# A change to a kernel

A Trainium2 kernel in raw Bass. Each change is traced through the code before it is run; then its result is given, and at the end why.

## The inputs

From the reference program:

~~~python
kernel_name = 'mk_prb_d1_jaxref_r8_455eb1'
~~~

The reference program's inputs, by name, type and shape:

~~~text
L0_attn_hidden_states: float32 [1, 1024, 512]
L0_attn_in_proj_w: float32 [18560, 512]
L0_attn_conv_w: float32 [10240, 1, 4]
L0_attn_conv_b: float32 [10240]
L0_attn_dt_bias: float32 [128]
L0_attn_A_log: float32 [128]
L0_attn_D: float32 [128]
L0_attn_norm_w: float32 [8192]
L0_attn_out_proj_w: float32 [512, 8192]
L0_ffn_c1_w: float32 [16, 512]
L0_ffn_c2_w: float32 [1792, 16]
L0_ffn_w1: float32 [1792, 512]
L0_ffn_w2t: float32 [1792, 512]
~~~

## The kernel

This version passes the check below. Parts that the changes do not touch are left out, as marked.

~~~python
from contextlib import ExitStack
import concourse.bass as bass
from concourse import mybir
F32 = mybir.dt.float32
BF16 = mybir.dt.bfloat16
F32R = mybir.dt.float32r
ALU = mybir.AluOpType
ACT = mybir.ActivationFunctionType
AX = mybir.AxisListType
P = 128
L = 1024
HID = 512
KT = HID // P
NH = 128
HD = 64
DIN = NH * HD
G = 8
N = 128
CW = 4
HG = NH // G
GC = HG * HD
XT = GC // P
WT = XT + 2
HALVES = 2
TH = L // HALVES
CH = TH // P
NT = L // P
# ... lines 28 to 30 left out
NB = INTER // BLK
# ... lines 32 to 37 left out
PARTS = 3
PAIRS = P // 2
SEG = PAIRS + PARTS * HG
ROWS = SEG + PARTS
FAR = -1.0e30
# ... lines 43 to 52 stand in the diff
    return ap.unsqueeze(axis).broadcast_to(shape)
def build(nc, hidden, wp, wdt, cw, cb, dt_bias, a_log, d_skip, norm_w, wout, c1, c2, w1, w2, out):
    sets = ExitStack()
    with sets:
        def sb(ctx, name, shape, dt=F32):
            return ctx.enter_context(nc.sbuf_tensor(name, shape, dt))
        def pb(ctx, name, shape, dt=F32):
            return ctx.enter_context(nc.psum_tensor(name, shape, dt))
# ... lines 61 to 67 stand in the diff
        acc = sb(sets, "acc", [P, CH, HID])
        xnp = sb(sets, "xnp", [P, HALVES, 2, KT, TH], F32R)
# ... lines 70 to 89 stand in the diff
        xnz = sb(ctx, "xnz", [P, KT, TH])
        xn1 = sb(ctx, "xn1", [P, KT, TH])
        w1s = sb(ctx, "w1s", [P, KT, INTER])
        w2s = sb(ctx, "w2s", [P, FT, HID])
        c1s = sb(ctx, "c1s", [P, KT, RANK])
        c2s = sb(ctx, "c2s", [RANK, INTER])
        wdts = sb(ctx, "wdts", [P, KT, NH])
        dtb = sb(ctx, "dtb", [P, NH])
        aneg = sb(ctx, "aneg", [P, NH])
        stats = sb(ctx, "stats", [P, NT, 6])
        mv = sb(ctx, "mv", [P, NT, 2])
        rstd = sb(ctx, "rstd", [P, NT])
        xn = sb(ctx, "xn", [P, 2, HID])
        tT = sb(ctx, "tT", [RANK, L])
# ... lines 104 to 106 left out
        hm = sb(ctx, "hm", [P, INTER])
        hmT = sb(ctx, "hmT", [P, FT, P])
        v = sb(ctx, "v", [P, NT, NH])
        av = sb(ctx, "av", [P, NT, NH])
# ... lines 111 to 117 stand in the diff
        s_w = {k: sem(f"p_w_{k}") for k in ("w1", "w2a", "w2b", "c", "dt")}
        s_spill = sem("p_spill")
        s_const = sem("p_const")
        s_bn = sem("p_bn")
# ... lines 122 to 130 left out
        s_cs = sem("p_cs")
        s_csm = sem("p_csm")
        s_csT = sem("p_csT")
# ... lines 134 to 142 left out
        s_o = sem("p_o")
        s_add = sem("p_add")
        s_pool = sem("p_pool")
# ... lines 146 to 153 stand in the diff
            return (xnz if t < CH else xn1)[:, :, (t % CH) * P:(t % CH + 1) * P]
        block = ctx.enter_context(nc.Block())
        @block.sync
        def _(sp):
            for t in range(NT):
                sp.dma_start(residual(t), hidden[t * P:(t + 1) * P, :]).then_inc(s_hid[t], 16)
            sp.dma_start(wdts[:], wdt).then_inc(s_w["dt"], 16)
            sp.dma_start(dtb[:], bc(dt_bias, 0, [P, NH])).then_inc(s_w["dt"], 16)
            sp.dma_start(aneg[:], bc(a_log, 0, [P, NH])).then_inc(s_w["dt"], 16)
            sp.dma_start(c1s[:], c1).then_inc(s_w["c"], 16)
            sp.dma_start(c2s[:], c2).then_inc(s_w["c"], 16)
# ... lines 165 to 171 stand in the diff
            sp.dma_start(nws[:], norm_w).then_inc(d_const, 16)
            for e in range(2):
# ... lines 174 to 180 stand in the diff
                sp.wait_ge(s_tab, 4 * (half + 1))
                sp.dma_start(tab_dram[half].rearrange("g p f -> p g f"),
                             tabs[:].rearrange("p g a c h -> p g (a c h)")).then_inc(s_spill, 16)
                sp.wait_ge(s_spill, 16 * (2 + (half + 1)))
            sp.wait_ge(s_add, NT)
            sp.dma_start(rest_dram, rest[:].rearrange("p c n -> p (c n)")).then_inc(s_spill, 16)
            sp.wait_ge(s_spill, 16 * (3 + HALVES))
        @block.gpsimd
        def _(pool):
            pool.memset(ident[:], 0.0).then_inc(s_pool, 1)
            pool.memset(upper[:], 1.0).then_inc(s_pool, 1)
            pool.memset(epsc[:], EPS).then_inc(s_const, 1)
            pool.wait_ge(s_pool, 2)
            pool.affine_select(out=ident[:], in_=ident[:], compare_op=ALU.not_equal, fill=1.0, base=0,
                               pattern=[[-1, P]], channel_multiplier=1).then_inc(s_const, 1)
            pool.affine_select(out=upper[:, 0, :], in_=upper[:, 0, :], compare_op=ALU.is_ge, fill=0.0, base=0,
                               pattern=[[1, P]], channel_multiplier=-1).then_inc(s_const, 1)
            pool.iota(ramp[:], pattern=[[-1, BLK]], base=BLK, channel_multiplier=0,
                      allow_small_or_imprecise_dtypes=True).then_inc(s_const, 1)
            for half in range(HALVES):
# ... lines 201 to 208 stand in the diff
                pool.tensor_copy(csb[:, m], flat).then_inc(s_seg, 1)
# ... lines 210 to 215 stand in the diff
            act.wait_ge(s_bn, 2 * NT)
            act.activation(rstd[:], mv[:, :, 1], ACT.Sqrt, bias=epsc[:, 0:1]).then_inc(s_std, 1)
            for t in range(NT):
                act.wait_ge(s_xt, t + 1)
                act.activation(normed(t),
                               banks[t % 2][:, 0:HID].rearrange("p (k c) -> p k c", k=KT),
                               ACT.Copy).then_inc(s_xnT, 1)
            for half in range(HALVES):
                act.wait_ge(s_xnT, CH * (half + 1))
                act.activation(xnp[:, half, 0], (xn1 if half else xnz)[:], ACT.Copy).then_inc(s_part, 1)
            act.wait_ge(s_w["dt"], 48)
            act.activation(aneg[:], aneg[:], ACT.Exp).then_inc(s_dact, 1)
            act.wait_ge(s_sp, 1)
            act.activation(av[:], av[:], ACT.Exp).then_inc(s_dact, 1)
            act.wait_ge(s_sp, 2)
            act.activation(tot[:], tot[:], ACT.Ln).then_inc(s_dact, 1)
            for half in range(2):
                act.wait_ge(s_r, half + 1)
                act.activation(tT[:, half * 512:(half + 1) * 512], banks[3][0:RANK, half * 512:(half + 1) * 512],
                               ACT.Copy).then_inc(s_rc, 1)
            for half in range(HALVES):
                act.wait_ge(s_csm, NT + half + 1)
# ... lines 238 to 246 stand in the diff
                if half:
                    act.wait_ge(s_spill, 16 * (2 + half))
                for k, src in ((1, av), (2, tot)):
                    act.activation(tabs[:, :, k].rearrange("p g c h -> p c g h"),
                                   src[:, c0:c1_, :].rearrange("p c (g h) -> p c g h", g=G),
                                   ACT.Exp).then_inc(s_tab, 1)
            tables(0)
            for t in range(NT):
                for n, b in enumerate((1, 0)):
# ... lines 256 to 258 left out
                    act.activation(hmT[:, 7 * b:7 * b + 7, :],
                                   banks[b][:, 0:7 * P].rearrange("p (f c) -> p f c", f=7),
                                   ACT.Copy).then_inc(s_htc, 1)
# ... lines 262 to 264 left out
        def _(dve):
            for t in range(NT):
# ... lines 267 to 273 left out
            for t in range(NT):
                if t >= 2:
                    dve.wait_ge(s_xt, t - 1)
                dve.tensor_scalar(xn[:, t % 2, :], residual(t), mv[:, t, 0:1], rstd[:, t:t + 1],
                                  ALU.subtract, ALU.mult).then_inc(s_xn, 1)
            dve.wait_ge(s_w["dt"], 48)
            for half in range(2):
                dve.wait_ge(s_dtm, half + 1)
                dve.tensor_tensor(v[:, half * CH:(half + 1) * CH, :],
                                  high[:, half * 512:(half + 1) * 512].rearrange("p (t h) -> p t h", t=CH),
                                  bc(dtb[:], 1, [P, CH, NH]), ALU.add).then_inc(s_v, 1)
# ... lines 285 to 290 left out
            dve.tensor_scalar(cs[:], tot[:], 1.0, None, ALU.subtract).then_inc(s_sp, 1)
            dve.wait_ge(s_sp, 2)
            dve.tensor_scalar(dt[:], cs[:], 0.0, None, ALU.is_equal).then_inc(s_v, 1)
            dve.wait_ge(s_v, 4)
            dve.tensor_tensor(cs[:], cs[:], dt[:], ALU.add).then_inc(s_v, 1)
            dve.wait_ge(s_v, 5)
            dve.reciprocal(cs[:], cs[:]).then_inc(s_v, 1)
# ... lines 298 to 302 left out
            dve.tensor_tensor(tot[:], tot[:], cs[:], ALU.mult).then_inc(s_v, 1)
# ... lines 304 to 307 left out
            dve.scalar_tensor_tensor(out=v[:], in0=dt[:], scalar=-1.0, in1=bc(aneg[:], 1, [P, NT, NH]),
                                     op0=ALU.mult, op1=ALU.mult).then_inc(s_sp, 1)
            for t in range(NT):
                dve.wait_ge(s_csm, t + 1)
                dve.tensor_copy(cs[:, t, :], banks[t % 2][:, 0:P]).then_inc(s_cs, 1)
                dve.tensor_copy(tot[:, t, :], banks[t % 2][:, P:2 * P]).then_inc(s_cs, 1)
                dve.wait_ge(s_cs, 3 * t + 2)
                dve.tensor_tensor(av[:, t, :], tot[:, t, :], cs[:, t, :], ALU.subtract).then_inc(s_cs, 1)
            dve.wait_ge(s_cs, 3 * NT)
            dve.tensor_scalar(av[:], av[:], 0.0, None, ALU.min).then_inc(s_cs, 1)
            def tables(half):
                c0, c1_ = half * CH, (half + 1) * CH
                dt_half = dt[:, c0:c1_, :].rearrange("p c (g h) -> p c g h", g=G)
                if half:
                    dve.wait_ge(s_spill, 16 * (2 + half))
# ... lines 323 to 328 left out
            for t in range(NT):
                inter = [banks[b][:].rearrange("p (a c) -> p a c", a=2)[:, :, 0:FN] for b in range(2)]
                dve.wait_ge(s_in, 2 * (t + 1))
                for b in range(2):
                    for a in range(2):
                        part = slice((2 * b + a) * (NB // 4), (2 * b + a + 1) * (NB // 4))
                        last = dve.tensor_reduce(mx[:, 0, part], inter[b][:, a].rearrange("p (n e) -> p n e", e=BLK),
# ... lines 336 to 338 left out
                for b in range(2):
                    for a in range(2):
                        part = slice((2 * b + a) * (NB // 4), (2 * b + a + 1) * (NB // 4))
                        last = dve.tensor_tensor(sel[:, part, :], inter[b][:, a].rearrange("p (n e) -> p n e", e=BLK),
                                                 bc(mx[:, 0, part], 2, [P, NB // 4, BLK]), ALU.is_equal)
                last.then_inc(s_m, 1)
                dve.wait_ge(s_m, 5 * t + 2)
                dve.tensor_tensor(sel[:], sel[:], bc(ramp[:], 1, [P, NB, BLK]), ALU.mult).then_inc(s_m, 1)
# ... lines 347 to 349 left out
                dve.tensor_tensor(sel[:], sel[:], bc(mx[:, 1, :], 2, [P, NB, BLK]), ALU.is_equal).then_inc(s_m, 1)
                dve.wait_ge(s_m, 5 * t + 5)
                for n, b in enumerate((1, 0)):
                    dve.wait_ge(s_h, 2 * t + n + 1)
                    hp = banks[2 + b][:].rearrange("p (a c) -> p a c", a=2)[:, :, 0:FN]
                    cols = slice(b * 2 * FN, (b + 1) * 2 * FN)
# ... lines 356 to 362 left out
                dve.wait_ge(s_xn, NT)
                dve.tensor_tensor(residual(t), banks[2][:, 0:HID], residual(t), ALU.add).then_inc(s_add, 1)
        @block.tensor
        def _(pe):
            pe.wait_ge(s_const, 4)
            for t in range(NT):
# ... lines 369 to 371 left out
                for k in range(KT):
                    last = pe.transpose(banks[t % 2][:, k * P:(k + 1) * P], xn[:, t % 2, k * P:(k + 1) * P], ident[:])
                last.then_inc(s_xt, 1)
            pe.wait_ge(s_w["dt"], 48)
            for half in range(2):
                pe.wait_ge(s_xnT, CH * (half + 1))
                for c in range(CH):
                    t = half * CH + c
                    for k in range(KT):
                        last = pe.matmul(high[:, t * P:(t + 1) * P], normed(t)[:, k, :], wdts[:, k, :],
                                         start=k == 0, stop=k == KT - 1)
                last.then_inc(s_dtm, 1)
            pe.wait_ge(s_w["c"], 32)
            for half in range(2):
                for k in range(KT):
                    last = pe.matmul(banks[3][0:RANK, half * 512:(half + 1) * 512], c1s[:, k, :],
                                     (xn1 if half else xnz)[:, k, :], start=k == 0, stop=k == KT - 1)
                last.then_inc(s_r, 1)
            def inner(t):
                for b in (1, 0):
                    for f in (3, 2) if b else (1, 0):
                        if t and f == 0:
                            pe.wait_ge(s_add, t)
                        for k in range(KT):
                            last = pe.matmul(banks[2 + f // 2][:, (f % 2) * 512:(f % 2) * 512 + FN],
                                             normed(t)[:, k, :], w1s[:, k, f * FN:(f + 1) * FN],
                                             start=k == 0, stop=k == KT - 1)
                    last.then_inc(s_h, 1)
            def gate(t, b):
                for f in (2 * b, 2 * b + 1):
                    last = pe.matmul(banks[b][:, (f % 2) * 512:(f % 2) * 512 + FN], tT[:, t * P:(t + 1) * P],
# ... lines 403 to 409 left out
            for t in range(NT):
                if t >= 2:
                    pe.wait_ge(s_cs, 3 * (t - 1))
                for a in range(2):
                    last = pe.matmul(banks[t % 2][:, a * P:(a + 1) * P], upper[:, a, :], v[:, t, :],
                                     start=True, stop=True)
                last.then_inc(s_csm, 1)
            pe.wait_ge(s_cs, 3 * NT)
            for half in range(HALVES):
                for c in range(CH):
# ... lines 420 to 426 stand in the diff
                if t:
                    inner(t)
                for n, b in enumerate((1, 0)):
                    pe.wait_ge(s_hm, 2 * t + n + 1)
                    for f in range(7):
                        last = pe.transpose(banks[b][:, f * P:(f + 1) * P], hm[:, (7 * b + f) * P:(7 * b + f + 1) * P],
                                            ident[:])
                    last.then_inc(s_ht, 1)
                for n, b in enumerate((1, 0)):
                    pe.wait_ge(s_htc, 2 * t + n + 1)
                    if t + 1 < NT:
                        gate(t + 1, b)
                    pe.wait_ge(s_w["w2b" if b else "w2a"], 16)
                    for f in range(7 * b, 7 * b + 7):
# ... lines 441 to 447 stand in the diff
        gT = [sb(ctx, f"gT{p}", [P, XT, TH]) for p in range(2)]
        wxp = sb(ctx, "wxp", [P, 2, 2, KT, P], F32R)
        wos = sb(ctx, "wos", [P, XT, HID])
# ... lines 451 to 458 stand in the diff
        xdec = sb(ctx, "xdec", [P, GC])
        ecs = sb(ctx, "ecs", [P, 2, XT, P])
        ya = sb(ctx, "ya", [P, XT, P])
        ysq = sb(ctx, "ysq", [P, XT, P])
# ... lines 463 to 467 left out
        rn = sb(ctx, "rn", [P, 2])
        d_cs, d_state_in, d_spill = (sem(x) for x in ("d_cs", "d_state_in", "d_spill"))
        d_wo = [sem(f"d_wo{n}") for n in range(PIECES)]
# ... lines 471 to 477 stand in the diff
            sem(x) for x in ("yo_mm", "st_mm", "xt_mm", "yd_mm", "sa_mm", "sb_mm", "g_mm", "o_mm", "q_mm"))
        e_a, e_b, y_sq, wo_n = (sem(x) for x in ("e_a", "e_b", "y_sq", "wo_n"))
        s_mul, s_add, u1_d, u2_d, u3_d, y_d, x_dt, x_dec, g_cp, m_mul, y_s, r_v, acc_d = (
            sem(x) for x in ("s_mul", "s_add", "u1_d", "u2_d", "u3_d", "y_d", "x_dt", "x_dec", "g_cp", "m_mul",
                             "y_s", "r_v", "acc_d"))
        y_rn = sem("y_rn")
        tb, X, Y, Z = banks
        CONVS = [sum(kind == "x" for kind, _ in ORDER[:n]) for n in range(TILES + 1)]
        def done(n):
            return n + CREDIT
        def place(q):
            u = q // CH
            return u, u // G, u % G, q % CH
        def tiles_of(q):
            u, _, _, c = place(q)
            if u + 1 == UNITS:
                return []
            return [(u + 1) * TILES + n for n in PLACES[c]]
        def tile(k):
            u = k // TILES
            kind, j = ORDER[k % TILES]
            return u, u // G, u % G, kind, j
        def convs(k):
            return k // TILES * WT + CONVS[k % TILES]
        def gates(k):
            return k - convs(k)
        def fresh(q):
            _, half, _, c = place(q)
            return half == 0 and c == 0
        def dead(q):
            _, half, _, c = place(q)
            return half == HALVES - 1 and c == CH - 1
        def tokens(q):
            c = q % CH
            return slice(c * P, (c + 1) * P)
        def bank(k):
            return tb[:, (k % 2) * TH:(k % 2 + 1) * TH]
# ... lines 515 to 526 stand in the diff
                sp.dma_start(tab[:, u % 2].rearrange("p a c h -> p (a c h)"), tab_dram[half, g]
                             ).then_inc(d_tab[u % 2], 16)
                for m in range(PARTS):
# ... lines 530 to 554 stand in the diff
            def load_state(u):
                q = u * CH
                sp.wait_ge(yo_mm, done(q - 1))
                sp.wait_ge(s_add, done(q - 1))
                sp.wait_ge(d_spill, 16 * G)
                sp.dma_start(S[:, 0], state_dram[u % G]).then_inc(d_state_in, 16)
            def leave(q):
                _, half, _, c = place(q)
                t = half * CH + c
                sp.wait_ge(acc_d, done(q + 1))
                sp.dma_start(out[t * P:(t + 1) * P, :], acc[:, c, :]).then_inc(d_out, 16)
            def renew(q):
                c = q % CH
# ... lines 568 to 584 stand in the diff
                    load_state(u + 1)
                if c == CH - 1 and half == 0:
                    spill(u)
                    if g == G - 1:
                        load_state(u + 1)
# ... lines 590 to 598 stand in the diff
            sp.wait_ge(d_out, 16 * NT)
            sp.wait_ge(d_spill, 16 * G)
        @block.tensor
        def _(pe):
            for s in (t_mm, yo_mm, st_mm, xt_mm, yd_mm, sa_mm, sb_mm, g_mm, o_mm, q_mm):
                pe.sem_inc(s, CREDIT)
            def project(k):
                _, half, _, _, _ = tile(k)
                pe.wait_ge(w_lo, done(k + 1))
# ... lines 608 to 612 left out
                for kk in range(KT):
                    for a, b in ((0, 0), (0, 1), (1, 0)):
                        last = pe.matmul(bank(k), wxp[:, k % 2, a, kk, :], xnp[:, half, b, kk, :],
                                         start=kk == 0 and a + b == 0, stop=kk == KT - 1 and a == 1)
                last.then_inc(t_mm, 1)
            def from_state(q):
                u, half, g, c = place(q)
                if fresh(q):
                    pe.sem_inc(yo_mm, 1)
# ... lines 622 to 627 stand in the diff
                pe.wait_ge(x_dec, done(q + 1))
                for t in range(XT):
                    last = pe.matmul(Z[:, t * P:(t + 1) * P], S[:, q % 2, t * P:(t + 1) * P], xT[u % 2][:, 1, tokens(q)],
                                     start=True, stop=True)
                last.then_inc(yo_mm, 1)
            def into_state(q):
                if dead(q):
                    pe.sem_inc(st_mm, 1)
# ... lines 636 to 643 left out
            def turn_x(q):
                u, _, _, c = place(q)
                pe.wait_ge(u1_d, done(q))
                pe.wait_ge(x_dec, done(q))
                if c == 0:
                    pe.wait_ge(silu_d, done(u * WT + XT))
                for t in range(XT):
                    last = pe.transpose(Z[:, t * P:(t + 1) * P], xT[u % 2][:, 2 + t, tokens(q)], ident[:])
                last.then_inc(xt_mm, 1)
            def diagonal(q):
# ... lines 654 to 656 left out
                for h in range(HG):
                    part = slice(h % 2 * HD, (h % 2 + 1) * HD)
                    last = pe.matmul(Y[part, h // 2 * P:(h // 2 + 1) * P], xdt[:, q % 2, h * HD:(h + 1) * HD], M[:, h, :],
                                     start=True, stop=True)
                last.then_inc(yd_mm, 1)
            def segment(q, n):
                for b in range(2):
                    head = n * (HG // 2) + b * (HG // 4)
                    last = pe.matmul(X[:, b * 512:(b + 1) * 512], segl[:, q // CH % 2, q % CH],
                                     segr[:, head:head + HG // 4, :].rearrange("p h t -> p (h t)"),
                                     start=True, stop=True)
                last.then_inc(sb_mm if n else sa_mm, 1)
            def segment_a(q):
                u, _, _, c = place(q)
                if c == 0:
                    pe.wait_ge(d_tab[u % 2], (u // 2 + 1) * 16 * (1 + PARTS))
                pe.wait_ge(d_cs, 16 * (q + 1))
# ... lines 674 to 679 left out
            def gram(q):
                u, _, _, c = place(q)
                pe.wait_ge(u3_d, done(q))
                if c == 0:
                    pe.wait_ge(silu_d, done((u + 1) * WT))
                pe.matmul(Y[:, 0:P], xT[u % 2][:, 0, tokens(q)], xT[u % 2][:, 1, tokens(q)], start=True, stop=True)
                pe.transpose(Y[:, P:2 * P], xT[u % 2][:, 0, tokens(q)], ident[:]).then_inc(g_mm, 1)
            def project_out(q):
                u, _, _, _ = place(q)
                pe.wait_ge(y_d, done(q + 1))
                for t in range(XT):
                    pe.wait_ge(wo_n, done(u * XT + t + 1))
                    last = pe.matmul(Y[:, 512:512 + HID], gT[u % 2][:, t, tokens(q)], wos[:, t, :],
                                     start=t == 0, stop=t == XT - 1)
                last.then_inc(o_mm, 1)
# ... lines 695 to 701 stand in the diff
                if k == 14:
                    turn_x(0)
                if k == 15:
# ... lines 705 to 710 left out
            for q in range(CELLS):
                ks = tiles_of(q)
                more = q + 1 < CELLS
# ... lines 714 to 733 left out
                if q + 2 < CELLS:
                    turn_x(q + 2)
        @block.scalar
        def _(act):
# ... lines 738 to 748 stand in the diff
                act.wait_ge(t_mm, done(k + 1))
                act.wait_ge(silu_d, done(n + 1 - CB))
                act.activation(conv[:, n % CB], bank(k), ACT.Identity, scale=cws[:, g, j, CW - 1:CW],
                               bias=cbs[:, g, j:j + 1]).then_inc(tap_d, 1)
            def gate(k):
                u, _, _, _, j = tile(k)
                act.wait_ge(t_mm, done(k + 1))
                if j == 0:
                    act.wait_ge(o_mm, done((u - 1) * CH))
# ... lines 758 to 764 left out
            def silu(k):
                u, _, _, kind, j = tile(k)
                if kind == "x":
                    n = convs(k)
                    act.wait_ge(conv_d, done(n + 1))
                    if n % WT == 0:
                        act.wait_ge(y_d, done((u - 1) * CH))
                    act.activation(xT[u % 2][:, j, :], conv[:, n % CB], ACT.Silu).then_inc(silu_d, 1)
            def exp_a(q):
                act.wait_ge(sa_mm, done(q + 1))
                act.wait_ge(yd_mm, done(q))
                act.activation(M[:, 0:HG // 2].rearrange("p h t -> p (h t)"), X[:], ACT.Exp).then_inc(e_a, 1)
            def exp_b(q):
                act.wait_ge(sb_mm, done(q + 1))
                act.activation(M[:, HG // 2:].rearrange("p h t -> p (h t)"), X[:], ACT.Exp).then_inc(e_b, 1)
            def square(q):
                u, _, _, _ = place(q)
# ... lines 782 to 784 left out
            def norm_out(u, n):
                act.wait_ge(d_wo[n], 16 * (u + 1))
                for t in range(n * XT // PIECES, (n + 1) * XT // PIECES):
# ... lines 788 to 798 stand in the diff
            for n in range(PIECES):
                norm_out(0, n)
            for q in range(CELLS):
# ... lines 802 to 807 stand in the diff
                    leave_bank(k)
                    if fill:
                        norm_out(q // CH, n)
                for k in ks[0:1]:
                    silu(k)
                if fill:
                    for n in range(2 if ks else 0, PIECES):
                        norm_out(q // CH, n)
                if more:
                    exp_a(q + 1)
# ... lines 818 to 823 stand in the diff
                    silu(k)
                for k in ks[3:4]:
                    leave_bank(k)
# ... lines 827 to 831 left out
        def _(pool):
            for s in (w_lo, y_rn):
                pool.sem_inc(s, CREDIT)
# ... lines 835 to 841 stand in the diff
                pool.wait_ge(acc_d, done(q - 1))
                pool.tensor_tensor(rn[:, q % 2:q % 2 + 1], var[:, q % 2:q % 2 + 1], nhalf[:], ALU.pow).then_inc(y_rn, 1)
            pool.memset(one[:], 1.0).then_inc(built, 1)
# ... lines 845 to 870 stand in the diff
                for k in tiles_of(q)[:4]:
                    low(k + 2)
                rnorm(q)
# ... lines 874 to 876 left out
        def _(dve):
            for s in (conv_step, conv_d, s_mul, s_add, u1_d, u2_d, u3_d, y_d, x_dt, x_dec, g_cp, m_mul, y_s, r_v, acc_d):
                dve.sem_inc(s, CREDIT)
            dve.wait_ge(d_const, 16 * 5)
            def convolve(k):
                u, half, g, kind, j = tile(k)
                if kind == "z":
# ... lines 884 to 888 left out
                for i in range(CW - 1):
# ... lines 890 to 892 left out
                    last = dve.scalar_tensor_tensor(out=conv[:, n % CB, back:], in0=bank(k)[:, 0:TH - back],
                                                    scalar=cws[:, g, j, i:i + 1], in1=conv[:, n % CB, back:],
                                                    op0=ALU.mult, op1=ALU.add)
                    if half == 1:
                        last = dve.scalar_tensor_tensor(out=conv[:, n % CB, 0:back], in0=halo[:, g, j, i:],
                                                        scalar=cws[:, g, j, i:i + 1], in1=conv[:, n % CB, 0:back],
                                                        op0=ALU.mult, op1=ALU.add)
                    last.then_inc(conv_step if i < CW - 2 else conv_d, 1)
            def heads(ap):
                return ap.rearrange("p (h d) -> p h d", h=HG)
            def scale_state(q):
                u, half, g, c = place(q)
                if fresh(q) or dead(q):
# ... lines 906 to 913 left out
                dve.tensor_tensor(heads(S[:, (q + 1) % 2]), heads(S[:, q % 2]), bc(tab[:, u % 2, 2, c], 2, [P, HG, HD]),
                                  ALU.mult).then_inc(s_mul, 1)
            def add_state(q):
                if dead(q):
                    dve.sem_inc(s_mul, 1)
                    dve.sem_inc(s_add, 1)
                    return
                dve.wait_ge(st_mm, done(q + 1))
                if fresh(q):
                    dve.wait_ge(yo_mm, done(q))
                    dve.sem_inc(s_mul, 1)
# ... lines 925 to 927 left out
                    dve.tensor_tensor(S[:, (q + 1) % 2], X[:], S[:, (q + 1) % 2], ALU.add).then_inc(s_add, 1)
            def decay_off(q):
                if fresh(q):
                    dve.sem_inc(u1_d, 1)
                    return
                dve.wait_ge(yo_mm, done(q + 1))
                dve.wait_ge(d_ecs[q % 2], 32 * (q // 2 + 1))
                dve.wait_ge(y_d, done(q))
                dve.tensor_tensor(ya[:].rearrange("p t i -> p (t i)"), Z[:],
                                  ecs[:, q % 2].rearrange("p t i -> p (t i)"), ALU.mult).then_inc(u1_d, 1)
            def skip(q):
                u, _, g, c = place(q)
                if c == 0:
                    dve.wait_ge(silu_d, done(u * WT + XT))
                dve.wait_ge(u1_d, done(q + 1))
                dve.wait_ge(y_d, done(q))
                for t in range(XT):
                    x = xT[u % 2][:, 2 + t, tokens(q)]
                    if fresh(q):
                        last = dve.tensor_scalar(ya[:, t, :], x, dch[:, g, t:t + 1], None, ALU.mult)
                    else:
                        last = dve.scalar_tensor_tensor(out=ya[:, t, :], in0=x, scalar=dch[:, g, t:t + 1], in1=ya[:, t, :],
# ... lines 950 to 956 left out
            def gate(q):
                u, _, _, c = place(q)
                if c == 0:
                    dve.wait_ge(z_d, done((u + 1) * XT))
# ... lines 961 to 963 left out
            def scale_x(q):
                u, _, _, c = place(q)
                if c == 0:
                    dve.wait_ge(d_tab[u % 2], (u // 2 + 1) * 16 * (1 + PARTS))
                dve.wait_ge(xt_mm, done(q + 1))
                dve.wait_ge(yd_mm, done(q - 1))
                dve.tensor_tensor(heads(xdt[:, q % 2]), heads(Z[:]), bc(tab[:, u % 2, 0, c], 2, [P, HG, HD]),
                                  ALU.mult).then_inc(x_dt, 1)
                dve.wait_ge(st_mm, done(q))
                dve.tensor_tensor(heads(xdec[:]), heads(Z[:]), bc(tab[:, u % 2, 1, c], 2, [P, HG, HD]),
                                  ALU.mult).then_inc(x_dec, 1)
            def take_gram(q):
# ... lines 976 to 978 left out
                dve.tensor_tensor(gb[:].rearrange("p a c -> p (a c)"), Y[:, 0:2 * P],
                                  upper[:].rearrange("p a c -> p (a c)"), ALU.mult).then_inc(g_cp, 1)
            def weigh(q, n):
                dve.wait_ge(e_b if n else e_a, done(q + 1))
                dve.wait_ge(g_cp, done(q + 1))
                hs = slice(n * (HG // 2), (n + 1) * (HG // 2))
                last = dve.scalar_tensor_tensor(out=M[:, hs], in0=M[:, hs], scalar=1.0,
                                                in1=bc(gb[:, 0, :], 1, [P, HG // 2, P]), op0=ALU.min, op1=ALU.mult)
# ... lines 987 to 996 left out
            def add_out(q):
                _, half, g, c = place(q)
                if half == 1 and g == 0:
                    dve.wait_ge(d_acc_in, 16 * (c + 1))
                dve.wait_ge(o_mm, done(q + 1))
                dve.wait_ge(y_rn, done(q + 1))
                dve.scalar_tensor_tensor(out=acc[:, c, :], in0=Y[:, 512:512 + HID], scalar=rn[:, q % 2:q % 2 + 1],
                                         in1=acc[:, c, :], op0=ALU.mult, op1=ALU.add).then_inc(acc_d, 1)
            for k in range(TILES):
# ... lines 1006 to 1014 left out
            for q in range(CELLS):
                ks = tiles_of(q)
                more = q + 1 < CELLS
# ... lines 1018 to 1040 left out
                if q + 2 < CELLS:
                    scale_x(q + 2)
                add_out(q)
def kernel(**inputs):
# ... lines 1045 to 1050 left out
    conv_dim = DIN + 2 * G * N
    def by_group(a):
        rest = a.shape[1:]
        x = a[:DIN].reshape(G, XT, P, *rest)
        b = a[DIN:DIN + G * N].reshape(G, 1, P, *rest)
        c = a[DIN + G * N:DIN + 2 * G * N].reshape(G, 1, P, *rest)
        return np.concatenate([b, c, x], axis=1)
    wx = by_group(w[DIN:DIN + conv_dim])
    wz = w[:DIN].reshape(G, XT, P, HID)
    wp = np.stack([(wx if kind == "x" else wz)[:, j] for kind, j in ORDER], axis=1)
    arrays = {
        "hidden": arr("attn_hidden_states").reshape(L, HID),
        "wp": wp.reshape(G, TILES, P, KT, P).transpose(0, 1, 4, 3, 2),
        "wdt": w[DIN + conv_dim:].reshape(NH, KT, P).transpose(2, 1, 0),
        "cw": by_group(arr("attn_conv_w").reshape(conv_dim, CW)).transpose(2, 0, 1, 3).reshape(P, G, WT * CW),
# ... lines 1066 to 1083 left out
~~~

## The check

Each version is built for the chip and then run in the instruction-level simulator with its race detector on. The run must end, and the outputs must be finite and agree with the reference within bounds. A version can fail by a data race, a semaphore race, a deadlock, NaN or inf, wrong values, a read of memory that it has not written, or a refusal by the build. The simulator fills memory that was never written with NaN and refuses most reads of bytes that still belong to an earlier tile.

## Change 1, to the kernel above

~~~diff
--- before.py
+++ after.py
@@ -43,10 +43,11 @@
 UNITS = HALVES * G
 CELLS = UNITS * CH
 PIECES = 4
+AHEAD = 3
 ORDER = [("x", 2), ("x", 3), ("z", 0), ("x", 4),
-         ("x", 5), ("x", 6), ("z", 1), ("x", 7), ("x", 8),
-         ("x", 9), ("x", 0), ("z", 2), ("x", 1),
-         ("z", 3), ("z", 4), ("z", 5), ("z", 6), ("z", 7)]
+         ("x", 5), ("x", 6), ("z", 1), ("x", 7), ("z", 2),
+         ("x", 8), ("x", 9), ("z", 3), ("x", 1),
+         ("x", 0), ("z", 4), ("z", 5), ("z", 6), ("z", 7)]
 TILES = len(ORDER)
 PLACES = [[0, 1, 2, 3], [4, 5, 6, 7, 8], [9, 10, 11, 12], [13, 14, 15, 16, 17]]
 def bc(ap, axis, shape):
@@ -61,7 +62,7 @@
         def sem(name):
             return sets.enter_context(nc.semaphore(name))
         cs_dram = nc.dram_tensor("cs_scratch", [PARTS, NH, L], BF16, kind="Internal").ap()
-        ecs_dram = nc.dram_tensor("ecs_scratch", [NH, L], F32, kind="Internal").ap()
+        ecs_dram = nc.dram_tensor("ecs_scratch", [NT, G, 2, XT, P], F32, kind="Internal").ap()
         tab_dram = nc.dram_tensor("tab_scratch", [HALVES, G, P, TABS * CH * HG], F32, kind="Internal").ap()
         state_dram = nc.dram_tensor("state_scratch", [G, P, GC], F32, kind="Internal").ap()
         rest_dram = nc.dram_tensor("rest_scratch", [P, CH * HID], F32, kind="Internal").ap()
@@ -70,20 +71,22 @@
         ident = sb(sets, "ident", [P, P])
         upper = sb(sets, "upper", [P, 2, P])
         epsc = sb(sets, "epsc", [P, 1])
-        wxs = sb(sets, "wxs", [P, 2, KT, P])
+        wxs = sb(sets, "wxs", [P, AHEAD, KT, P])
         cws = sb(sets, "cws", [P, G, WT, CW])
         cbs = sb(sets, "cbs", [P, G, WT])
         nws = sb(sets, "nws", [P, G, XT])
         dch = sb(sets, "dch", [P, G, XT])
-        d_w = [sem(f"d_w{b}") for b in range(2)]
+        segl = sb(sets, "segl", [ROWS, 2, CH, P], BF16)
+        segr = sb(sets, "segr", [ROWS, HG, P], BF16)
+        d_w = [sem(f"d_w{b}") for b in range(AHEAD)]
         d_const = sem("d_const")
         banks = [pb(sets, f"bank{i}", [P, 1024]) for i in range(4)]
         prologue(nc, sb, sem, banks, xnp, acc, ident, upper, epsc, hidden, wdt, dt_bias, a_log, c1, c2, w1, w2,
-                 cs_dram, ecs_dram, tab_dram, rest_dram, wp, wxs, d_w, cw, cb, norm_w, d_skip, cws, cbs, nws, dch, d_const)
-        scan(nc, sb, sem, banks, wxs, d_w, xnp, acc, ident, upper, epsc, wp, wout, cws, cbs, nws, dch, d_const,
+                 cs_dram, ecs_dram, tab_dram, rest_dram, wp, wxs, segl, segr, d_w, cw, cb, norm_w, d_skip, cws, cbs, nws, dch, d_const)
+        scan(nc, sb, sem, banks, wxs, segl, segr, d_w, xnp, acc, ident, upper, epsc, wp, wout, cws, cbs, nws, dch, d_const,
              cs_dram, ecs_dram, tab_dram, rest_dram, state_dram, out)
 def prologue(nc, sb, sem, banks, xnp, acc, ident, upper, epsc, hidden, wdt, dt_bias, a_log, c1, c2, w1, w2,
-             cs_dram, ecs_dram, tab_dram, rest_dram, wp, wxs, d_w, cw, cb, norm_w, d_skip, cws, cbs, nws, dch, d_const):
+             cs_dram, ecs_dram, tab_dram, rest_dram, wp, wxs, segl, segr, d_w, cw, cb, norm_w, d_skip, cws, cbs, nws, dch, d_const):
     TT = G * HG
     with ExitStack() as ctx:
         rest = sb(ctx, "rest", [P, CH, HID])
@@ -111,7 +114,6 @@
         dt = sb(ctx, "dt", [P, NT, NH])
         cs = sb(ctx, "cs", [P, NT, NH])
         tot = sb(ctx, "tot", [P, NT, NH])
-        csT = sb(ctx, "csT", [P, NT, P])
         tabs = sb(ctx, "tabs", [P, G, TABS, CH, HG])
         csb = sb(ctx, "csb", [P, PARTS, L], BF16)
         s_hid = [sem(f"p_hid{t}") for t in range(NT)]
@@ -146,8 +148,12 @@
         s_part = sem("p_part")
         s_seg = sem("p_seg")
         s_ecs = sem("p_ecs")
+        s_perm = sem("p_perm")
+        s_mask = sem("p_mask")
+        s_stage = sem("p_stage")
         s_split = sem("p_split")
         high = banks[2]
+        csT = xn[:].rearrange("p b (t c) -> p (b t) c", c=P)
         def residual(t):
             return acc[:, t, :] if t < CH else rest[:, t - CH, :]
         def normed(t):
@@ -165,7 +171,7 @@
             sp.dma_start(w1s[:], w1).then_inc(s_w["w1"], 16)
             for name, part in (("w2b", slice(7, FT)), ("w2a", slice(0, 7))):
                 sp.dma_start(w2s[:, part], w2[:, part]).then_inc(s_w[name], 16)
-            for t in range(2):
+            for t in range(AHEAD):
                 sp.dma_start(wxs[:, t], wp[0, t]).then_inc(d_w[t], 16)
             sp.dma_start(cws[:].rearrange("p g t k -> p g (t k)"), cw).then_inc(d_const, 16)
             sp.dma_start(cbs[:], cb).then_inc(d_const, 16)
@@ -174,7 +180,7 @@
                 sp.dma_start(dch[e * HD:(e + 1) * HD], d_skip[e].unsqueeze(0).broadcast_to([HD, G, XT])
                              ).then_inc(d_const, 16)
             sp.wait_ge(s_ecs, 1)
-            sp.dma_start(ecs_dram, v[:].rearrange("p t h -> p (t h)")).then_inc(s_spill, 16)
+            sp.dma_start(ecs_dram.rearrange("c g e t i -> (g e t) c i"), v[:]).then_inc(s_spill, 16)
             sp.wait_ge(s_seg, 2 * PARTS - 1)
             sp.dma_start(cs_dram.rearrange("m h t -> h m t"), csb[:]).then_inc(s_spill, 16)
             for half in range(HALVES):
@@ -201,8 +207,12 @@
                 pool.wait_ge(s_part, half + 1)
                 pool.tensor_tensor(xnp[:, half, 1], (xn1 if half else xnz)[:], xnp[:, half, 0],
                                    ALU.subtract).then_inc(s_split, 1)
-            pool.wait_ge(s_ecs, 1)
-            flat = csT[:].rearrange("p t c -> p (t c)")
+            pool.wait_ge(s_csm, NT)
+            pool.wait_ge(s_cs, 3 * NT)
+            pool.tensor_copy(v[:].rearrange("p c (g e t) -> p (c g) e t", g=G, e=2),
+                             cs[:].rearrange("p c (g t e) -> p (c g) e t", g=G, e=2)).then_inc(s_perm, 1)
+            pool.wait_ge(s_csT, 2)
+            flat = csT.rearrange("p t c -> p (t c)")
             for m in range(PARTS):
                 if m:
                     pool.wait_ge(s_seg, 2 * m)
@@ -210,6 +220,25 @@
                 if m < PARTS - 1:
                     pool.wait_ge(s_seg, 2 * m + 1)
                     pool.tensor_tensor(flat, flat, csb[:, m], ALU.subtract).then_inc(s_seg, 1)
+            pool.memset(segl[:], 1.0).then_inc(s_mask, 1)
+            pool.memset(segr[:], 0.0).then_inc(s_mask, 1)
+            pool.wait_ge(s_mask, 2)
+            pool.affine_select(out=segl[:], in_=segl[:], compare_op=ALU.is_ge, fill=0.0, base=0,
+                               pattern=[[0, 2], [0, CH], [1, P]], channel_multiplier=-2).then_inc(s_mask, 1)
+            pool.affine_select(out=segr[:], in_=segr[:], compare_op=ALU.is_ge, fill=FAR, base=0,
+                               pattern=[[0, HG], [1, P]], channel_multiplier=-2).then_inc(s_mask, 1)
+            pool.wait_ge(s_mask, 4)
+            pool.affine_select(out=segl[:], in_=segl[:], compare_op=ALU.is_ge, fill=0.0, base=1,
+                               pattern=[[0, 2], [0, CH], [-1, P]], channel_multiplier=2).then_inc(s_stage, 1)
+            pool.wait_ge(s_stage, 1)
+            pool.memset(segr[PAIRS:], 0.0).then_inc(s_stage, 1)
+            pool.wait_ge(s_stage, 2)
+            pool.memset(segl[PAIRS:], 1.0).then_inc(s_mask, 1)
+            pool.wait_ge(s_mask, 5)
+            for m in range(PARTS):
+                pool.affine_select(out=segr[:], in_=segr[:], compare_op=ALU.not_equal, fill=-1.0, base=-PAIRS - m * HG,
+                                   pattern=[[-1, HG], [0, P]], channel_multiplier=1).then_inc(s_stage, 1)
+                pool.wait_ge(s_stage, m + 3)
         @block.scalar
         def _(act):
             act.wait_ge(s_const, 4)
@@ -238,9 +267,8 @@
                 act.activation(csT[:, half * CH:(half + 1) * CH, :],
                                banks[1][:, half * 512:(half + 1) * 512].rearrange("p (t c) -> p t c", t=CH),
                                ACT.Copy).then_inc(s_csT, 1)
-            act.wait_ge(s_csT, 2)
-            act.activation(v[:].rearrange("p t h -> p (t h)"), csT[:].rearrange("p t c -> p (t c)"),
-                           ACT.Exp).then_inc(s_ecs, 1)
+            act.wait_ge(s_csm, NT + 3)
+            act.activation(v[:].rearrange("p t h -> p (t h)"), banks[0][:], ACT.Exp).then_inc(s_ecs, 1)
             def tables(half):
                 c0, c1_ = half * CH, (half + 1) * CH
                 act.wait_ge(s_cs, 3 * NT + 1)
@@ -420,7 +448,12 @@
                     t = half * CH + c
                     last = pe.transpose(banks[1][:, t * P:(t + 1) * P], cs[:, t, :], ident[:])
                 last.then_inc(s_csm, 1)
+            pe.wait_ge(s_perm, 1)
+            for t in range(NT):
+                last = pe.transpose(banks[0][:, t * P:(t + 1) * P], v[:, t, :], ident[:])
+            last.then_inc(s_csm, 1)
             pe.wait_ge(s_csT, 2)
+            pe.wait_ge(s_ecs, 1)
             for b in (1, 0):
                 gate(0, b)
             for t in range(NT):
@@ -441,7 +474,7 @@
                         last = pe.matmul(banks[2][:, 0:HID], hmT[:, f, :], w2s[:, f, :],
                                          start=f == 7, stop=f == 6)
                 last.then_inc(s_o, 1)
-def scan(nc, sb, sem, banks, wxs, d_w, xnp, acc, ident, upper, epsc, wp, wout, cws, cbs, nws, dch, d_const,
+def scan(nc, sb, sem, banks, wxs, segl, segr, d_w, xnp, acc, ident, upper, epsc, wp, wout, cws, cbs, nws, dch, d_const,
          cs_dram, ecs_dram, tab_dram, rest_dram, state_dram, out):
     with ExitStack() as ctx:
         xT = [sb(ctx, f"xT{p}", [P, WT, TH]) for p in range(2)]
@@ -451,8 +484,6 @@
         conv = sb(ctx, "conv", [P, CB, TH])
         halo = sb(ctx, "halo", [P, G, WT, CW - 1])
         tab = sb(ctx, "tab", [P, 2, TABS, CH, HG])
-        segl = sb(ctx, "segl", [ROWS, 2, CH, P], BF16)
-        segr = sb(ctx, "segr", [ROWS, HG, P], BF16)
         M = sb(ctx, "M", [P, HG, P])
         S = sb(ctx, "S", [P, 2, GC])
         xdt = sb(ctx, "xdt", [P, 2, GC])
@@ -471,7 +502,7 @@
         d_out, d_acc_in = sem("d_out"), sem("d_acc_in")
         d_ecs = [sem(f"d_ecs{p}") for p in range(2)]
         d_tab = [sem(f"d_tab{p}") for p in range(2)]
-        built, stage = sem("built"), sem("stage")
+        built = sem("built")
         w_hi, w_lo, t_mm, tap_d, conv_step, conv_d, silu_d, z_d = (
             sem(x) for x in ("w_hi", "w_lo", "t_mm", "tap_d", "conv_step", "conv_d", "silu_d", "z_d"))
         yo_mm, st_mm, xt_mm, yd_mm, sa_mm, sb_mm, g_mm, o_mm, q_mm = (
@@ -515,12 +546,12 @@
         block = ctx.enter_context(nc.Block())
         @block.sync
         def _(sp):
-            sp.wait_ge(built, 10)
+            sp.wait_ge(built, 2)
             def load_tile(k):
                 if k < UNITS * TILES:
                     u, _, g, _, _ = tile(k)
-                    sp.wait_ge(w_lo, done(k - 1))
-                    sp.dma_start(wxs[:, k % 2], wp[g, k % TILES]).then_inc(d_w[k % 2], 16)
+                    sp.wait_ge(w_lo, done(k - AHEAD + 1))
+                    sp.dma_start(wxs[:, k % AHEAD], wp[g, k % TILES]).then_inc(d_w[k % AHEAD], 16)
             def load_tab(u):
                 half, g = u // G, u % G
                 sp.wait_ge(s_add, done((u - 1) * CH))
@@ -530,25 +561,6 @@
                     sp.dma_start(segl[PAIRS + m * HG:PAIRS + (m + 1) * HG, u % 2],
                                  cs_dram[m, g * HG:(g + 1) * HG, half * TH:(half + 1) * TH].rearrange(
                                      "h (c t) -> h c t", c=CH)).then_inc(d_tab[u % 2], 16)
-            def load_row(q):
-                if q < CELLS:
-                    _, half, g, c = place(q)
-                    t0 = (half * CH + c) * P
-                    sp.wait_ge(sb_mm, done(q))
-                    sp.dma_start(segr[SEG:], cs_dram[:, g * HG:(g + 1) * HG, t0:t0 + P]).then_inc(d_cs, 16)
-            def load_ecs(q):
-                if q < CELLS:
-                    _, half, g, c = place(q)
-                    t0 = (half * CH + c) * P
-                    sp.wait_ge(u1_d, done(q - 1))
-                    for e in range(2):
-                        rows = ecs_dram[g * HG:(g + 1) * HG, t0:t0 + P].rearrange("(t e) i -> e t i", e=2)[e]
-                        sp.dma_start(ecs[e * HD:(e + 1) * HD, q % 2], bc(rows, 0, [HD, XT, P])).then_inc(d_ecs[q % 2], 16)
-            def load_out(u):
-                sp.wait_ge(o_mm, done(u * CH))
-                for n in range(PIECES):
-                    part = slice(n * XT // PIECES, (n + 1) * XT // PIECES)
-                    sp.dma_start(wos[:, part], wout[u % G][:, part]).then_inc(d_wo[n], 16)
             def spill(u):
                 sp.wait_ge(s_add, done((u + 1) * CH))
                 sp.dma_start(state_dram[u % G], S[:, 0]).then_inc(d_spill, 16)
@@ -568,17 +580,10 @@
                 sp.wait_ge(d_out, 16 * (c + 1))
                 sp.dma_start(acc[:, c, :], rest_dram[:, c * HID:(c + 1) * HID]).then_inc(d_acc_in, 16)
             load_tab(0)
-            load_row(0)
-            load_ecs(0)
-            load_ecs(1)
-            load_out(0)
-            for k in range(2, TILES + 2):
+            for k in range(AHEAD, TILES + AHEAD):
                 load_tile(k)
-            load_row(1)
             for q in range(CELLS):
                 u, half, g, c = place(q)
-                if c == 0 and u:
-                    load_out(u)
                 if c == 1 and u + 1 < UNITS:
                     load_tab(u + 1)
                 if c == CH - 2 and half and g + 1 < G:
@@ -590,9 +595,7 @@
                 if q >= 2 and (q - 2) // CH == G - 1:
                     renew(q - 2)
                 for i, k in enumerate(tiles_of(q)):
-                    load_tile(k + 2)
-                load_row(q + 2)
-                load_ecs(q + 2)
+                    load_tile(k + AHEAD)
                 if q and (q - 1) // CH % G == G - 1:
                     leave(q - 1)
             leave(CELLS - 1)
@@ -622,6 +625,7 @@
                     return
                 if c == 0:
                     pe.wait_ge(d_state_in, 16 * (g + 1))
+                    pe.wait_ge(silu_d, done(u * WT + XT + 1))
                 else:
                     pe.wait_ge(s_add, done(q))
                 pe.wait_ge(x_dt, done(q + 1))
@@ -695,7 +699,7 @@
             def square_sum(q):
                 pe.wait_ge(y_s, done(q + 1))
                 pe.matmul(Y[:, 2 * P:2 * P + 1], ys[:], one[:], start=True, stop=True).then_inc(q_mm, 1)
-            pe.wait_ge(built, 10)
+            pe.wait_ge(built, 2)
             for k in range(TILES):
                 if k == 13:
                     segment_a(0)
@@ -738,11 +742,30 @@
             for s in (w_hi, tap_d, silu_d, z_d, e_a, e_b, y_sq, wo_n):
                 act.sem_inc(s, CREDIT)
             act.wait_ge(d_const, 16 * 5)
+            def load_row(q):
+                if q < CELLS:
+                    _, half, g, c = place(q)
+                    t0 = (half * CH + c) * P
+                    act.wait_ge(sb_mm, done(q))
+                    act.dma_start(segr[SEG:], cs_dram[:, g * HG:(g + 1) * HG, t0:t0 + P]).then_inc(d_cs, 16)
+            def load_ecs(q):
+                if q < CELLS:
+                    _, half, g, c = place(q)
+                    act.wait_ge(u1_d, done(q - 1))
+                    for e in range(2):
+                        act.dma_start(ecs[e * HD:(e + 1) * HD, q % 2].rearrange("p t i -> p (t i)"),
+                                      bc(ecs_dram[half * CH + c, g, e].rearrange("t i -> (t i)"), 0, [HD, XT * P])
+                                      ).then_inc(d_ecs[q % 2], 16)
+            def load_out(u):
+                act.wait_ge(o_mm, done(u * CH))
+                for n in range(PIECES):
+                    part = slice(n * XT // PIECES, (n + 1) * XT // PIECES)
+                    act.dma_start(wos[:, part], wout[u % G][:, part]).then_inc(d_wo[n], 16)
             def high(k):
                 if k < UNITS * TILES:
-                    act.wait_ge(d_w[k % 2], 16 * (k // 2 + 1))
+                    act.wait_ge(d_w[k % AHEAD], 16 * (k // AHEAD + 1))
                     act.wait_ge(t_mm, done(k - 1))
-                    act.activation(wxp[:, k % 2, 0], wxs[:, k % 2], ACT.Copy).then_inc(w_hi, 1)
+                    act.activation(wxp[:, k % 2, 0], wxs[:, k % AHEAD], ACT.Copy).then_inc(w_hi, 1)
             def tap(k):
                 _, _, g, _, j = tile(k)
                 n = convs(k)
@@ -788,11 +811,16 @@
                     act.activation(wos[:, t, :], wos[:, t, :], ACT.Copy, scale=nws[:, u % G, t:t + 1]).then_inc(wo_n, 1)
             high(0)
             high(1)
+            load_row(0)
+            load_ecs(0)
+            load_ecs(1)
+            load_out(0)
             for k in range(TILES):
                 if k == 15:
                     exp_a(0)
                 if k == 16:
                     exp_b(0)
+                    load_row(1)
                 leave_bank(k)
                 if k:
                     silu(k - 1)
@@ -802,6 +830,9 @@
                 ks = tiles_of(q)
                 more = q + 1 < CELLS
                 fill = q % CH == 0 and q > 0
+                if fill:
+                    load_out(q // CH)
+                load_ecs(q + 2)
                 for k in tiles_of(q - 1)[3:] if q else []:
                     silu(k)
                 for n, k in enumerate(ks[0:2]):
@@ -818,6 +849,7 @@
                 square(q)
                 if more:
                     exp_b(q + 1)
+                load_row(q + 2)
                 for k in ks[2:3]:
                     leave_bank(k)
                 for k in ks[1:2]:
@@ -835,7 +867,7 @@
             def low(k):
                 if k < UNITS * TILES:
                     pool.wait_ge(w_hi, done(k + 1))
-                    pool.tensor_tensor(wxp[:, k % 2, 1], wxs[:, k % 2], wxp[:, k % 2, 0],
+                    pool.tensor_tensor(wxp[:, k % 2, 1], wxs[:, k % AHEAD], wxp[:, k % 2, 0],
                                        ALU.subtract).then_inc(w_lo, 1)
             def rnorm(q):
                 pool.wait_ge(r_v, done(q + 1))
@@ -845,26 +877,6 @@
             pool.memset(nhalf[:], -0.5).then_inc(built, 1)
             low(0)
             low(1)
-            pool.memset(segl[:], 1.0).then_inc(built, 1)
-            pool.memset(segr[:], 0.0).then_inc(built, 1)
-            pool.wait_ge(built, 4)
-            pool.affine_select(out=segl[:], in_=segl[:], compare_op=ALU.is_ge, fill=0.0, base=0,
-                               pattern=[[0, 2], [0, CH], [1, P]], channel_multiplier=-2).then_inc(built, 1)
-            pool.affine_select(out=segr[:], in_=segr[:], compare_op=ALU.is_ge, fill=FAR, base=0,
-                               pattern=[[0, HG], [1, P]], channel_multiplier=-2).then_inc(built, 1)
-            pool.wait_ge(built, 6)
-            pool.affine_select(out=segl[:], in_=segl[:], compare_op=ALU.is_ge, fill=0.0, base=1,
-                               pattern=[[0, 2], [0, CH], [-1, P]], channel_multiplier=2).then_inc(stage, 1)
-            pool.wait_ge(stage, 1)
-            pool.memset(segr[PAIRS:], 0.0).then_inc(stage, 1)
-            pool.wait_ge(stage, 2)
-            pool.memset(segl[PAIRS:], 1.0).then_inc(built, 1)
-            pool.wait_ge(built, 7)
-            for m in range(PARTS):
-                pool.affine_select(out=segr[:], in_=segr[:], compare_op=ALU.not_equal, fill=-1.0, base=-PAIRS - m * HG,
-                                   pattern=[[-1, HG], [0, P]], channel_multiplier=1).then_inc(stage, 1)
-                pool.wait_ge(stage, m + 3)
-                pool.sem_inc(built, 1)
             for k in range(TILES):
                 low(k + 2)
             for q in range(CELLS):
~~~

### Trace

1. Hunks in order.
   - Constants: `AHEAD = 3`; `ORDER` permuted.
   - `ecs_dram` reshaped to [NT, G, 2, XT, P].
   - `wxs` and `d_w` get three slots; `segl` and `segr` move to the outer stack.
   - Prologue: `csT` becomes a view of `xn`; new `s_perm`, `s_mask`, `s_stage`; `AHEAD` first loads; new `ecs_dram` store pattern.
   - Pool: permuted copy `cs` to `v`, and the mask building moved in.
   - ACT: Exp from `banks[0]` into `v`. PE: eight transposes into `banks[0]`, and a wait on `s_ecs`.
   - Scan SP: `load_row`, `load_ecs` and `load_out` leave; `load_tile` runs three ahead; `built` waits become 2.
   - PE `from_state` gains a `silu_d` wait.
   - ACT gains the three loaders; pool drops the mask code.

2. `ORDER`. x tiles: 2,3,4,5,6,7,8,9,1,0, ten, which is WT. z tiles: 0..7, eight, which is XT. Total 18, and `PLACES` still ends at 17. The z order stays ascending, so `gates(k)` matches j. The eighth conv is x9 at place 10, C (j=1) is the ninth at place 12, B (j=0) the tenth at 13. `turn_x` and `skip` wait for `u * WT + XT`, the eight x tiles: right. `gram` waits for `(u + 1) * WT`, both B and C: right. `from_state` reads `xT[u % 2][:, 1, ...]`, which is C, and waits for `u * WT + XT + 1`, the ninth: exact.

3. Does the permuted schedule block? Cell c=2 takes places 9..12. ACT does silu(9), later silu(10), and leaves silu(12) to the start of cell c=3, by `for k in tiles_of(q - 1)[3:]`. `turn_x(q + 2)` ends PE's cell c=2 and needs silu(10), which ACT reaches in that cell. In c=3, `ks` is 13..17; ACT evacuates 13 and 14, then does silu(13), before `exp_a(q + 1)`. `gram(q + 1)` needs silu(13), hence project(13), project(14) and convolve(13). PE's and DVE's order inside a cell is in lines left out. No printed line shows a cycle; this remains the open point of the order change.

4. Weight ring. `load_tile(k)` waits for `done(k - AHEAD + 1)`: for k=3 one real `low`, that of tile 0, the previous owner of slot 0. For k=20 it needs low(17); the pool loop reaches low(19). `low` waits for `w_hi`, so ACT's read of the slot is over as well. Load range 3..20 is followed by k+3 for k=18, that is 21: no gap and no duplicate. `high(k)` waits for `16 * (k // AHEAD + 1)` on `d_w[k % AHEAD]`: k=0,1,2 want 16, k=3 wants 32, k=287 wants 16*96 on slot 2. One load per slot is in flight, since the next one follows the `low` that followed its wait. Closed.

5. `csT` on `xn`. xn is [P, 2, 512]; "p b (t c) -> p (b t) c" with c=128 gives [P, 8, 128] in one stride. ACT's first write waits for `s_csm` of NT + half + 1, incremented by PE after all the xn transposes; the Trainium skill's TensorE page states that matmuls complete in program order, and a transpose is a matmul. DVE's xn writes came before those transposes. Pool rewrites `flat` in place only after `s_csT` reaches 2, and the old second reader, Exp on csT, is gone. Closed.

6. Permuted copy. Pool waits for `s_csm` NT (all matmuls reading v complete) and `s_cs` 24 (cs complete; the 25th increment is issued only after a wait for 24). The output view is h = 16g + 8e + t and the input h = 16g + 2t + e; c and g merge because 8*16 = 128. Both operands are SBUF, legal for Pool. PE transposes v after `s_perm` 1 into `banks[0][:, 0:1024]`; DVE's last read of that bank is covered by PE's `s_cs` 3*NT wait. `s_csm` then totals 8+2+1 = 11 = NT+3, ACT's wait. ACT reads the bank and overwrites v, whose transposes are complete. PE waits for `s_ecs` before `gate(0)` reuses the bank. No cycle: csT copies need counts 9 and 10, which precede `s_perm`.

7. DRAM layout. Partition (g e t) of v holds chunk c, token i. The store "c g e t i -> (g e t) c i" is [128, 8, 128], strides merging at 128. The load takes `[half * CH + c, g, e]`, 1024 contiguous values, spread over 64 partitions at e*64. The old load took head 2t+e for the same e and t: same values. `s_spill` still counts 16, 32, 48, 64, 80 against unchanged waits, and the SP waits for it before the prologue's end.

8. Masks. `s_mask` 2 after the memsets, 4 after the selects; `s_stage` 1 after the third select, 2 after the segr memset; `s_mask` 5 after the segl memset; `s_stage` 3, 4, 5 in the loop with waits m+3. Each dependent Pool instruction has a completion wait. The last wait means the Pool work is finished before its block ends. In scan `built` receives 1 each from `one` and `nhalf`, so 2 is the full count. `stage` has no remaining user.

9. Loaders on ACT. `load_row(0)`, `load_ecs(0)`, `load_ecs(1)`, `load_out(0)` need only credits. `load_row(1)` follows `exp_b(0)`, which waited for `sb_mm` done(1), the same count. `load_row(q + 2)` follows `exp_b(q + 1)` likewise. `load_ecs(q + 2)` at the head of cell q waits for u1 of cell q. Could that be produced only after ACT proceeds? `scale_x(q + 1)`, at the end of DVE's cell q-1, needs `turn_x(q + 1)`, which waits for u1(q); so `decay_off(q)` lies in DVE's cell q-1 or earlier. Its own needs, y_d(q-1), `from_state(q)` and the landing of `load_ecs(q)`, rest on ACT's cell q-1 or earlier; at a unit boundary C's silu is at the start of c=3. For q=0 it is a bare `sem_inc`. `load_out(u)` waits for o_mm of the unit before, needed by `add_out` in DVE's previous cell. No cycle. Overwrites of `ecs`, `segr` and `wos` keep their former waits.

10. Space. Prologue: +2048 (third wxs slot) +6144 (segl, segr) -4096 (csT) = +4096 bytes per partition. Scan: +2048. Outer stack: acc 8192, xnp 32768, ident, upper and epsc 1540, wxs 6144, const tables 2112, segl and segr 6144: 56900. The visible prologue tensors at FT=14 come to about 148 KB, plus c1s, mx, sel and ramp, whose sizes and types (RANK, BLK) are left out; the sum can land close to the limit of about 208 KiB on either side. CB is likewise unseen in scan. The total cannot be formed exactly, so a build refusal stays possible but unshown.

11. Weighing. All printed counters, layouts and buffer lifetimes agree. The riskiest new access is the reuse of v and `banks[0]` for the permuted transpose, closed by `pe.wait_ge(s_perm, 1)` and `pe.wait_ge(s_ecs, 1)`. Remaining doubts are the late B tile under the unseen cell order (a hang) and the SBUF total (a refusal). The forecast is a pass with moderate confidence.

Verdict before the run: it passes the check (chance of passing: 66 in 100).

### Result

The version failed with a data race.

~~~text
RaceCondition: Single-core race (core 0)
WRITE(ecs) without proper synchronization with prior op WRITE(ecs) that updates d_ecs0 to 80, but this WRITE only waited on d_ecs0 >= 64. Both are SDMA packets (numbered per (queue, engine) ring, over the whole run, in the order their producers registered them): prior is packets on HWDGE queue of Activation (qActDynamicHW) engines 0,1,2,3,4,5,6,7,8,9,10,11,12,13,14,15 (#16 on engine 0); current is packets on HWDGE queue of Activation (qActDynamicHW) engines 0,1,2,3,4,5,6,7,8,9,10,11,12,13,14,15 (#26 on engine 0): same ring (engine 0), but no packet from #16 up to (not including) #26 carries DM [cut]
Prior Instruction I-10939 : ACT DMACopy wait:S[u1_d]>=11 out=[dt.float32@ecs_set:[[2048, 64], [1, 1024]]] in=[dt.float32@ecs_scratch_set+2048:[[0, 64], [1, 1024]]] queue=qActDynamicHW mode=Copy oob_is_err=True cce_op=AluOpType.bypass single_packet=False ant_dge_precooked=False  update:S[d_ecs0]+=16
Current Instruction I-11029 : ACT DMACopy wait:S[u1_d]>=13 out=[dt.float32@ecs_set:[[2048, 64], [1, 1024]]] in=[dt.float32@ecs_scratch_set+34816:[[0, 64], [1, 1024]]] queue=qActDynamicHW mode=Copy oob_is_err=True cce_op=AluOpType.bypass single_packet=False ant_dge_precooked=False  update:S[d_ecs0]+=16
~~~

## Trying a fix

By its count 80 and offset 2048, the prior write is `load_ecs(4)`, e=0; wait 13 and offset 34816 make the current one `load_ecs(6)`, e=0, in the same slot. The ring note is cut. Cell 4 is `fresh`, so `decay_off` bumps `u1_d` without waiting for `d_ecs`: that count proves no landing. Formerly SP's later 128-partition `load_tile` DMAs, awaited through `w_lo`, likely covered every engine of the ring. Moving `load_ecs` to ACT's ring set the race off: `load_row` there has only three partitions. A repair can order `load_ecs(q)` after both loads of q-2: 32 * (q // 2) on its slot, 96 here. The issuer suits best: one wait covers every cell. Printed `load_row` and `load_out` have consumers that wait for their data.

~~~diff
--- before.py
+++ after.py
@@ -753,4 +753,6 @@
                     _, half, g, c = place(q)
                     act.wait_ge(u1_d, done(q - 1))
+                    if q >= 2:
+                        act.wait_ge(d_ecs[q % 2], 32 * (q // 2))
                     for e in range(2):
                         act.dma_start(ecs[e * HD:(e + 1) * HD, q % 2].rearrange("p t i -> p (t i)"),
~~~

ACT now sees both earlier loads of the slot complete, 96 before `load_ecs(6)`, so neither half can be overwritten in flight. The wait counts all increments issued on that semaphore so far, and the next follow it, so it adds no semaphore race. It depends only on DMAs already issued, hence no cycle, and takes no space. A later fault hidden behind this race, in the permuted order or the last cells, is the remaining risk; a pass is likelier. Chance of passing: 77 in 100.

The patched version passed the check.

The pass confirms that the added count orders each `ecs` load after the previous one in its slot; the patched version was not run on a chip. The patch cures the fault. The wait adds to `u1_d` only for a load issued at the head of a `fresh` cell, such as `load_ecs(6)` in cell 4; elsewhere `u1_d` already implies that count. ACT gives up issuing such a load while the earlier one may still be in flight. By the printed lines a `d_ecs` wait in `decay_off` before its early `sem_inc` would also order the pair; it was not run. What formerly protected the pair was given only as likely.

## Why change 1 failed

The Trainium skill's DMA page gives the deciding rule: a later descriptor on one queue may finish its write before an earlier one, and an intermediate semaphore count does not show which data has landed; a full count does. Before the change, `load_tile(38)` waited on SP for tile 36, issued after `load_ecs(4)`, to land. A late packet of load 4 could corrupt cell 6 on a chip too, though load 4 is issued two cells earlier; not run.

The trace in hindsight. Step 9 went wrong: "Overwrites of `ecs`, `segr` and `wos` keep their former waits." It assumed that unchanged wait text keeps the ordering when the queue changes. It had noted the "bare `sem_inc`" for q=0 alone, and only for deadlock, not for the later fresh cells such as 4; evaluating load 6 would have shown no wait past 64. Step 11's "buffer lifetimes agree" falls with it.

On the old SP queue the strongly ordered increment of tile 36, by the DMA page, covers earlier writes on the same engines. On ACT, no printed line waits for `load_ecs(5)` or `load_out(1)` to land before `load_ecs(6)`, and a `load_row` has a slowest dimension of 3, so by that page it uses at most three engines. The patched version waits for the landing itself and does not lean on other traffic in the ring.

To carry over. When DMA loads move to another issuing queue, recheck each buffer's overwrite for a completion wait on the previous load, or on later DMAs of the same queue that between them follow it on every engine it uses. Look especially at cells whose consumer returns early and only increments the release semaphore, where later waited-on packets of the old queue may have supplied the order.
